# A change to a kernel

A Trainium2 kernel in raw Bass. Each change is traced through the code before it is run; then its result is given, and at the end why.

## The inputs

From the reference program:

~~~python
kernel_name = 'mk_decoder_preln_d1_seqx_r4_4657a9'
~~~

The reference program's inputs, by name, type and shape:

~~~text
x: float32 [8, 256, 512]
ctx_2048: float32 [8, 256, 512]
L0_attn_in_proj_w: float32 [10272, 512]
L0_attn_conv_w: float32 [6144, 1, 4]
L0_attn_conv_b: float32 [6144]
L0_attn_dt_bias: float32 [32]
L0_attn_A_log: float32 [32]
L0_attn_D: float32 [32]
L0_attn_norm_w: float32 [4096]
L0_attn_out_proj_w: float32 [512, 4096]
L0_ffn_gate_up_proj: float32 [4, 512, 1024]
L0_ffn_down_proj: float32 [4, 512, 512]
~~~

## The kernel

This version passes the check below. Parts that the changes do not touch are left out, as marked.

~~~python
from contextlib import ExitStack
import concourse.bass as bass
from concourse import mybir
F32 = mybir.dt.float32
F32R = mybir.dt.float32r
BF16 = mybir.dt.bfloat16
ALU = mybir.AluOpType
ACT = mybir.ActivationFunctionType
AX_X = mybir.AxisListType.X
P = 128
E = 512
KT = E // P
NB, S = 8, 256
TOK = NB * S
# ... lines 15 to 20 left out
HPG = H // G
# ... lines 22 to 25 left out
CTAPS = 4
CP = CTAPS + 1
XH = 8
XD = S // XH
# ... lines 30 to 34 left out
def after(eng, sem, value):
    if isinstance(value, int) and value <= 0:
        return
    eng.wait_ge(sem, value)
def placed(eng, value):
    return value if isinstance(value, int) else eng.snap(value)
def back(g, s, d, n):
    return g + (s - d) // n, (s - d) % n
# ... lines 43 to 76 left out
def prepare(nc, sh, half):
    n = f"p{half}_"
    with ExitStack() as ctx:
        def sb(name, shape, dt):
            return ctx.enter_context(nc.sbuf_tensor(n + name, shape, dt))
        def ps(name):
            return ctx.enter_context(nc.psum_tensor(n + name, [P, 512], F32))
# ... lines 84 to 114 left out
        hi_ok = sh.sem(n + "hi_ready")
# ... lines 116 to 129 left out
        with nc.Block() as block:
# ... lines 131 to 172 left out
            def _(dve):
# ... lines 174 to 218 left out
                for r in range(3):
# ... lines 220 to 225 left out
                    dve.tensor_scalar(rows[:, 3 + r, SEG_L:SEG_L + HALF], rows[:, r, SEG_R:SEG_R + HALF],
                                      -1.0, None, ALU.mult).then_inc(chain, 1)
# ... lines 228 to 279 left out
def state_inputs(nc, sh, half):
    n = f"b{half}_"
    NC = 2 * NQ
    with ExitStack() as ctx:
        def sb(name, shape, dt):
            return ctx.enter_context(nc.sbuf_tensor(n + name, shape, dt))
        def ps(name):
            return ctx.enter_context(nc.psum_tensor(n + name, [P, 512], F32))
        raw = sb("raw", [P, 2, KT, P], F32)
# ... lines 289 to 312 left out
        with nc.Block() as block:
            @block.sync
            def _(sp):
                def body(g):
                    for i in range(2):
                        at = placed(sp, col(g, i))
                        after(sp, w_lo_ok, 2 * g + i - 1)
                        sp.dma_start(raw[:, i, :, :], winv[:, :, bass.ds(at, P)]).then_inc(w_ld[i], 16)
# ... lines 321 to 367 left out
            def _(act):
                def split(g, i, first):
# ... lines 370 to 373 left out
                    act.activation(w_hi[:, i, :, :], raw[:, i, :, :], ACT.Copy).then_inc(w_hi_ok, 1)
# ... lines 375 to 380 left out
                def copy(g, b, first):
# ... lines 382 to 384 left out
                    act.activation(cbt[:, b, :], prod[b][:, 0:TRI], ACT.Copy).then_inc(out_ok, 1)
                def body(g, first, second=False):
                    for c in range(NC):
# ... lines 388 to 395 left out
                        act.activation(cb[:, c, :], pin[c][:, :], ACT.Identity,
                                       bias=sh.convp[:, bass.ds(j, 1), CTAPS],
                                       scale=sh.convp[:, bass.ds(j, 1), CTAPS - 1]).then_inc(tap_ok, 1)
# ... lines 399 to 413 left out
            def _(dve):
                def gated(g, c):
# ... lines 416 to 418 left out
                    dve.scalar_tensor_tensor(out=o, in0=o, scalar=1.0, in1=cb[:, c, :],
                                             op0=ALU.add, op1=ALU.mult).then_inc(bc_ok, 1)
                def body(g, first):
                    for c in range(NC):
                        j = cpar(g, c // NQ)
                        dve.wait_ge(tap_ok, NC * g + c + 1)
                        for d in range(1, CTAPS):
# ... lines 426 to 428 left out
                            dve.scalar_tensor_tensor(out=o, in0=two(pin[c][:, :])[:, :, 0:S - d],
                                                     scalar=sh.convp[:, bass.ds(j, 1), CTAPS - 1 - d], in1=o,
                                                     op0=ALU.mult, op1=ALU.add).then_inc(conv_ok, 1)
# ... lines 432 to 439 left out
def state_space(nc, sh, half):
    n = f"s{half}_"
    NS = NQ * HPG
    NT = CHUNK // P
    NSTR = 3 * HPG
    RING = 4
# ... lines 446 to 453 left out
    with ExitStack() as ctx:
        def sb(name, shape, dt):
            return ctx.enter_context(nc.sbuf_tensor(n + name, shape, dt))
        def ps(name):
            return ctx.enter_context(nc.psum_tensor(n + name, [P, 512], F32))
        raw = sb("raw", [P, RING, 512], F32)
# ... lines 460 to 481 left out
        sem = lambda name: sh.sem(n + name)
# ... lines 483 to 485 left out
        scaled, hi_ok, lo_ok = sem("o_scaled"), sem("whi_ready"), sem("wlo_ready")
# ... lines 487 to 508 left out
        def known(first, s, d):
            return not first or s >= d
# ... lines 511 to 516 left out
        with nc.Block() as block:
            @block.sync
            def _(sp):
                def load(kind, t, g):
# ... lines 521 to 526 left out
                    if kind == "w":
                        sp.dma_start(raw[:, slot, :].rearrange("p (k c) -> p k c", k=KT),
                                     winv[:, :, bass.ds(at, P)]).then_inc(raw_ld[slot], 16)
                    else:
                        sp.dma_start(raw[:, slot, :], woutv[bass.ds(at, P * E)].rearrange("(p e) -> p e", e=E)).then_inc(
                            raw_ld[slot], 16)
                def load_seg(g, j, first):
# ... lines 534 to 536 left out
                    sp.dma_start(seg[32 * j:32 * j + 6, :],
                                 sh.d_seg[bass.ds(at, 1), :, :].rearrange("h r c -> (h r) c")).then_inc(
# ... lines 539 to 543 left out
                def step(g, s, first=False, last=False, tail=False, swap=False):
# ... lines 545 to 564 left out
            def _(pe):
# ... lines 566 to 604 left out
                def step(g, s, first=False, last=False, tail=False):
# ... lines 606 to 638 left out
                    if known(first, s, 2) and not (tail and s >= 2):
                        g2, s2 = back(g, s, 2, NS)
# ... lines 641 to 654 left out
            def _(act):
                def split(kind, t, g, first):
# ... lines 657 to 659 left out
                    if kind == "w":
# ... lines 661 to 663 left out
                        act.activation(w_hi[:, t, :, :], raw[:, slot, :].rearrange("p (k c) -> p k c", k=KT),
                                       ACT.Copy).then_inc(hi_ok, 1)
                    else:
                        if not first:
                            act.wait_ge(out_ok, NT * NQ * g)
                        act.activation(raw[:, slot, :], raw[:, slot, :], ACT.Copy,
                                       scale=sh.normw[:, bass.ds(HPG * g + t, 1)]).then_inc(scaled, 1)
                        act.wait_ge(scaled, HPG * g + t + 1)
                        act.activation(o_hi[:, t, :], raw[:, slot, :], ACT.Copy).then_inc(hi_ok, 1)
                def step(g, s, first=False, last=False, tail=False):
                    k = NS * g + s
                    if not tail:
# ... lines 676 to 680 left out
                        act.activation(cb[:, :], b_hs[s % 2][:, :], ACT.Identity,
                                       bias=sh.convp[:, bass.ds(j, 1), CTAPS],
                                       scale=sh.convp[:, bass.ds(j, 1), CTAPS - 1]).then_inc(tap_ok, 1)
# ... lines 684 to 687 left out
                    if known(first, s, 1) and not (tail and s >= 1):
# ... lines 689 to 692 left out
                        act.activation(sg[:, s1 % 2, :], b_gate[:, :], ACT.Tanh, scale=0.5).then_inc(gtanh_ok, 1)
# ... lines 694 to 701 left out
                    if known(first, s, 2) and not (tail and s >= 2):
                        g2, s2 = back(g, s, 2, NS)
                        act.wait_ge(h_ok, k - 1)
                        if s2 % HPG == 0 and not first:
                            act.wait_ge(out_ok, NT * (NQ * g2 + s2 // HPG - 1))
                        act.activation(h_hi[:, s2 // HPG, s2 % HPG, :], hf[:, s2 % 2, :], ACT.Copy).then_inc(hhi_ok, 1)
                        if s2 % HPG:
                            if known(first, s, 3):
                                act.wait_ge(sum_ok, k - 2)
                            act.activation(sq[:, :], hf[:, s2 % 2, :], ACT.Square).then_inc(sq_ok, 1)
# ... lines 712 to 715 left out
            def _(pool):
                def split(kind, t, g):
                    i = nth(kind, t, g)
                    pool.wait_ge(hi_ok, i + 1)
# ... lines 720 to 724 left out
                def step(g, s, first=False, last=False, tail=False):
# ... lines 726 to 734 left out
                    if known(first, s, 2) and not (tail and s >= 2):
                        g2, s2 = back(g, s, 2, NS)
                        pool.wait_ge(hhi_ok, k - 1)
                        pool.tensor_tensor(h_lo[:, s2 // HPG, s2 % HPG, :], hf[:, s2 % 2, :],
                                           h_hi[:, s2 // HPG, s2 % HPG, :].bitcast(F32), ALU.subtract).then_inc(
                            hlo_ok, 1)
                        u2, j2 = NQ * g2 + s2 // HPG, s2 % HPG
                        if j2 == 0:
                            if known(first, s, 2 + HPG):
                                pool.wait_ge(var_ok, u2)
                            pool.tensor_tensor(sqsum[:, :], hf[:, s2 % 2, :], hf[:, s2 % 2, :], ALU.mult).then_inc(
                                sum_ok, 1)
                        else:
                            pool.wait_ge(sq_ok, (HPG - 1) * u2 + j2)
                            if known(first, s, 3):
                                pool.wait_ge(sum_ok, k - 2)
                            pool.tensor_tensor(sqsum[:, :], sqsum[:, :], sq[:, :], ALU.add).then_inc(sum_ok, 1)
                for t in range(PRE):
                    split("w", t, 0)
                walk(pool, step, NS, G, 3)
            @block.vector
            def _(dve):
                def add(s, u, i):
# ... lines 758 to 762 left out
                    dve.scalar_tensor_tensor(out=a, in0=b_out[:, :], scalar=rstd[:, i:i + 1], in1=a,
                                             op0=ALU.mult, op1=ALU.add).then_inc(acc_ok, 1)
                def step(g, s, first=False, last=False, tail=False, swap=False):
                    k = NS * g + s
                    if not tail:
                        j = head(g, s)
                        dve.wait_ge(tap_ok, k + 1)
                        for d in range(1, CTAPS):
# ... lines 771 to 773 left out
                            dve.scalar_tensor_tensor(out=o, in0=two(b_hs[s % 2][:, :])[:, :, 0:S - d],
                                                     scalar=sh.convp[:, bass.ds(j, 1), CTAPS - 1 - d], in1=o,
                                                     op0=ALU.mult, op1=ALU.add).then_inc(conv_ok, 1)
                    prev1 = known(first, s, 1) and not (tail and s >= 1)
                    if prev1:
                        g1, s1 = back(g, s, 1, NS)
                        j1, q1 = head(g1, s1), s1 // HPG
                        dve.wait_ge(turn_ok, k)
                        if known(first, s, 3):
                            dve.wait_ge(y_ok, k - 2)
                        dve.tensor_tensor(xt[:, s1 % 2, :, :], b_turn[:, :].rearrange("p (t c) -> p t c", c=P),
                                          sh.dt_half[:, bass.ds(j1, 1), q1 * NT:(q1 + 1) * NT].rearrange(
                                              "p a t -> p (a t)").unsqueeze(2).broadcast_to([P, NT, P]),
                                          ALU.mult).then_inc(xt_ok, 1)
                    if not tail:
                        dve.wait_ge(tanh_ok, k + 1)
                        dve.scalar_tensor_tensor(out=xs[:, s % 4, :], in0=xs[:, s % 4, :], scalar=1.0,
                                                 in1=cb[:, :], op0=ALU.add, op1=ALU.mult).then_inc(xs_ok, 1)
                    for u, i in tiles(EARLY, g, s, first):
                        add(s, u, i)
                    if prev1:
                        dve.wait_ge(gtanh_ok, k)
                        dve.scalar_tensor_tensor(out=sg[:, s1 % 2, :], in0=sg[:, s1 % 2, :], scalar=1.0,
                                                 in1=b_gate[:, :], op0=ALU.add, op1=ALU.mult).then_inc(sg_ok, 1)
                        dve.wait_ge(exp_ok, 2 * k)
                        m = lm[:, s1 % 2, :, :].rearrange("p b c -> p (b c)")
                        dve.tensor_tensor(m, m, cbt[:, s1, :], ALU.mult).then_inc(m_ok, 1)
                    u = stats(g, s, first)
                    if u is not None:
# ... lines 803 to 805 left out
                        dve.tensor_scalar(vare[:, :], b_var, 1.0 / (HPG * P), NORM_EPS, ALU.mult,
                                          ALU.add).then_inc(vare_ok, 1)
                    if known(first, s, 2) and not (tail and s >= 2):
                        g2, s2 = back(g, s, 2, NS)
                        j2 = head(g2, s2)
                        dve.wait_ge(y_ok, k - 1)
                        if known(first, s, 4):
                            dve.wait_ge(hlo_ok, k - 3)
                            dve.wait_ge(sum_ok, k - 3)
                        dve.scalar_tensor_tensor(out=hf[:, s2 % 2, :], in0=xs[:, s2 % 4, :],
                                                 scalar=sh.dskip[:, bass.ds(j2, 1)], in1=b_y[:, :],
                                                 op0=ALU.mult, op1=ALU.add).then_inc(skip_ok, 1)
                        dve.wait_ge(skip_ok, k - 1)
                        dve.wait_ge(sg_ok, k - 1)
                        dve.tensor_tensor(hf[:, s2 % 2, :], hf[:, s2 % 2, :], sg[:, s2 % 2, :],
                                          ALU.mult).then_inc(h_ok, 1)
                    for u, i in tiles(TILES, g, s, first):
                        add(s, u, i)
                    if first or swap:
                        dve.wait_ge(cbt_ld[s], 32 if swap else 16)
                walk(dve, step, NS, G, HPG + 2, swap=SWAP)
def finish(nc, sh, half):
    n = f"f{half}_"
    with ExitStack() as ctx:
        def sb(name, shape, dt):
            return ctx.enter_context(nc.sbuf_tensor(n + name, shape, dt))
# ... lines 832 to 835 left out
        xn = sb("xn", [P, HT, E], F32)
# ... lines 837 to 842 left out
        rows = slice(half * HALF, (half + 1) * HALF)
        with nc.Block() as block:
            @block.sync
            def _(sp):
                sp.dma_start(sh.d_x1[rows, :].rearrange("(t p) e -> p t e", p=P), sh.acc[:, :, :]).then_inc(x1_st, 16)
                for i in range(2):
                    sp.wait_ge(xn_ok, HT // 2 * (i + 1))
                    t = slice(HT // 2 * i, HT // 2 * (i + 1))
# ... lines 851 to 859 left out
            def _(dve):
                for t in range(HT):
                    dve.bn_stats(stats[:, t, :], sh.acc[:, t, :]).then_inc(stat_ok, 1)
                for t in range(HT):
                    dve.wait_ge(stat_ok, t + 1)
                    dve.bn_aggr(mv[:, t, :], stats[:, t, :]).then_inc(stat_ok, 1)
                dve.wait_ge(stat_ok, 2 * HT)
                dve.tensor_scalar(vare[:, :], mv[:, :, 1], LN_EPS, None, ALU.add).then_inc(vare_ok, 1)
                dve.wait_ge(rstd_ok, 1)
                for t in range(HT):
                    dve.tensor_scalar(xn[:, t, :], sh.acc[:, t, :], mv[:, t, 0:1], rstd[:, t:t + 1],
                                      ALU.subtract, ALU.mult).then_inc(xn_ok, 1)
def walk(eng, step, steps, rounds, tail, swap=None):
    for s in range(steps):
        step(0, s, first=True)
    start = 1
    if swap:
        with eng.Fori(1, swap) as g:
            for s in range(steps):
                step(g, s)
        for s in range(steps):
            step(swap, s, swap=True)
        start = swap + 1
    with eng.Fori(start, rounds - 1) as g:
        for s in range(steps):
            step(g, s)
    for s in range(steps):
        step(rounds - 1, s, last=True)
    for s in range(tail):
        step(rounds, s, tail=True)
def cross_attention(nc, sh):
    n = "x_"
    NS = 4
    ROUNDS = TOK // P // NS
    HH = P // XD
    NM = KT * HH
    PARTS = 3
    PK = PARTS * XD
    LOW = (2, 1)
    SCALE = float(XD) ** -0.5
    with ExitStack() as ctx:
        def sb(name, shape, dt):
# ... lines 902 to 923 stand in the diff
        hi_ok = [sem("q_hi_ready"), sem("k_hi_ready")]
        stack_ok = [sem("q_stack_ready"), sem("k_stack_ready")]
# ... lines 926 to 933 stand in the diff
            return not first or s >= d
        def landed(g, s):
            return 16 * (NS // 2 * g + s // 2 + 1)
        with nc.Block() as block:
            @block.sync
            def _(sp):
                def step(g, s, first=False, last=False, tail=False):
                    k = NS * g + s
                    if not tail:
                        at = placed(sp, k * P)
                        for w in range(2):
                            if known(first, s, 1):
                                sp.wait_ge(stack_ok[w], k)
                            rows = src[w][bass.ds(at, P), :].rearrange("(h p) e -> p h e", p=XD)
                            for c in range(PARTS):
                                sp.dma_start(raw[w][XD * c:XD * (c + 1), :, :], rows).then_inc(raw_ld[w], 16)
                    if known(first, s, 3):
                        g3, s3 = back(g, s, 3, NS)
                        to = placed(sp, (NS * g3 + s3) * P)
                        sp.wait_ge(o_ok, k - 2)
                        sp.dma_start(sh.d_x2[bass.ds(to, P), :], o[:, s3 % 2, :]).then_inc(o_st[s3 % 2], 16)
                    if known(first, s, 1) and not (tail and s >= 1):
                        g1, s1 = back(g, s, 1, NS)
                        of = placed(sp, (NS * g1 + s1) * P)
                        sp.dma_start(vt[:, s1 % 2, :, :], sh.d_ctxT.rearrange("(i p) t -> p i t", p=P)[
                            :, :, bass.ds(of, P)]).then_inc(v_ld[s1 % 2], 16)
                        sp.dma_start(x1[:, s1 % 2, :], sh.d_x1[bass.ds(of, P), :]).then_inc(x1_ld[s1 % 2], 16)
                walk(sp, step, NS, ROUNDS, 3)
                for i in range(2):
                    sp.wait_ge(o_st[i], 16 * (NS // 2 * ROUNDS))
# ... lines 964 to 972 stand in the diff
                        elif known(first, s, 1):
                            pool.wait_ge(stack_ok[1], k)
                        else:
                            pool.wait_ge(mrow_set, 1)
                        low = slice(XD * LOW[w], XD * (LOW[w] + 1))
# ... lines 978 to 984 stand in the diff
                    i, j = m // KT, m % KT
                    if m >= 3:
# ... lines 987 to 1009 stand in the diff
                                  stop=(i == KT - 1), tile_position=(0, XD * h))
                def sums(i):
                    for h in range(HH):
                        c = slice(XD * h, XD * (h + 1))
                        mm = pe.matmul(b_sum[c, :], sh.onesf[:, :], pt[:, i, h, :], start=(i == 0),
                                       stop=(i == KT - 1), tile_position=(0, XD * h))
                    mm.then_inc(pv_ok, 1)
                def step(g, s, first=False, last=False, tail=False):
                    k = NS * g + s
                    old = known(first, s, 1)
                    ps = (s - 1) % NS
# ... lines 1021 to 1032 stand in the diff
                            if m % HH == 1 and m > 2 * HH:
                                sums(m // HH - 2)
                    if old:
                        sums(KT - 2)
# ... lines 1037 to 1043 stand in the diff
                    if old:
                        values(k, g, s, first, ps, KT - 1)
                        sums(KT - 1)
                walk(pe, step, NS, ROUNDS, 1)
            @block.scalar
            def _(act):
                def high(w, h, k, s, first):
                    if h == 0:
# ... lines 1052 to 1060 stand in the diff
                            if known(first, s, 2) and h == 0:
                                act.wait_ge(pv_ok, KT * (k - 2) + i + 1)
# ... lines 1063 to 1099 stand in the diff
                        if not tail:
                            i, j = m // KT, m % KT
# ... lines 1102 to 1109 stand in the diff
                            dve.wait_ge(m_ok, k)
                        part = [mrow[:, :, :].rearrange("p j (h c) -> p j h c", c=XD)[:, :, :, r] for r in range(3)]
                        c = NPART * k
                        dve.tensor_scalar(part[0], mx[:, :, :], -1.0, None, ALU.mult).then_inc(part_ok, 1)
                        dve.wait_ge(part_ok, c + 1)
                        dve.scalar_tensor_tensor(out=mrest[:, 0, :, :], in0=mx[:, :, :], scalar=-1.0, in1=part[0],
                                                 op0=ALU.mult, op1=ALU.subtract).then_inc(part_ok, 1)
                        dve.wait_ge(part_ok, c + 2)
                        dve.tensor_copy(part[1], mrest[:, 0, :, :]).then_inc(part_ok, 1)
                        dve.wait_ge(part_ok, c + 3)
                        dve.tensor_tensor(mrest[:, 1, :, :], mrest[:, 0, :, :], part[1], ALU.subtract).then_inc(
# ... lines 1121 to 1126 stand in the diff
    n = "e_"
    NT = TOK // P
    with ExitStack() as ctx:
        def sb(name, shape, dt):
            return ctx.enter_context(nc.sbuf_tensor(n + name, shape, dt))
        stats = sb("stats", [P, NT, 6], F32)
        mv = sb("mv", [P, NT, 2], F32)
        vare = sb("vare", [P, NT], F32)
        rstd = sb("rstd", [P, NT], F32)
        xn = sb("xn", [P, 2, E], F32)
        turned = [ctx.enter_context(nc.psum_tensor(f"{n}turned{i}", [P, 512], F32)) for i in range(2)]
        x_ld = [sh.sem(f"{n}x_loaded{e}") for e in range(NE)]
        stat_ok, vare_ok, rstd_ok = sh.sem(n + "stats_done"), sh.sem(n + "variance_ready"), sh.sem(n + "rstd_ready")
        xn_ok, turn_ok = sh.sem(n + "xn_ready"), sh.sem(n + "turned_ready")
        hi_ok, lo_ok = sh.sem(n + "hi_ready"), sh.sem(n + "lo_ready")
        with nc.Block() as block:
            @block.sync
            def _(sp):
                xv = sh.d_x2.rearrange("(t p e) c -> e p t c", e=NE, p=P)
                for e in range(NE):
                    sp.dma_start(sh.x2[:, e * KT:(e + 1) * KT, :], xv[e]).then_inc(x_ld[e], 16)
            @block.gpsimd
            def _(pool):
                for e in range(NE):
                    pool.wait_ge(vare_ok, e + 1)
                    t = slice(e * KT, (e + 1) * KT)
                    pool.tensor_tensor(rstd[:, t], vare[:, t], sh.neghalf[:, 0:KT], ALU.pow).then_inc(rstd_ok, 1)
            @block.tensor
            def _(pe):
                for t in range(NT):
                    pe.wait_ge(xn_ok, t + 1)
                    after(pe, lo_ok, t - 1)
                    for k in range(KT):
                        mm = pe.transpose(turned[t % 2][:, k * P:(k + 1) * P], xn[:, t % 2, k * P:(k + 1) * P],
                                          sh.ident[:, :])
                    mm.then_inc(turn_ok, 1)
            @block.scalar
            def _(act):
                for t in range(NT):
                    act.wait_ge(turn_ok, t + 1)
                    act.activation(sh.e_hi[:, :, t * P:(t + 1) * P],
                                   turned[t % 2][:, :].rearrange("p (k c) -> p k c", k=KT), ACT.Copy).then_inc(
                        hi_ok, 1)
            @block.vector
            def _(dve):
                def lo(t):
                    dve.wait_ge(hi_ok, t + 1)
# ... lines 1174 to 1176 left out
                for t in range(NT):
                    if t % KT == 0:
# ... lines 1179 to 1186 left out
                        dve.tensor_scalar(vare[:, t:t + KT], mv[:, t:t + KT, 1], LN_EPS, None, ALU.add).then_inc(
                            vare_ok, 1)
                        dve.wait_ge(rstd_ok, e + 1)
                    after(dve, turn_ok, t - 1)
                    dve.tensor_scalar(xn[:, t % 2, :], sh.x2[:, t, :], mv[:, t, 0:1], rstd[:, t:t + 1],
                                      ALU.subtract, ALU.mult).then_inc(xn_ok, 1)
# ... lines 1193 to 1195 left out
def experts(nc, sh):
    n = "m_"
    NS = FI // P
    NSTR = 3 * NS
    with ExitStack() as ctx:
        def sb(name, shape, dt):
            return ctx.enter_context(nc.sbuf_tensor(n + name, shape, dt))
        def ps(name):
            return ctx.enter_context(nc.psum_tensor(n + name, [P, 512], F32))
        sem = lambda name: sh.sem(n + name)
        RING = 4
        raw = sb("raw", [P, RING, 512], F32)
        w_hi = sb("w_hi", [P, 2 * NS, KT, P], F32R)
        w_lo = sb("w_lo", [P, 2 * NS, KT, P], F32R)
        d_hi = sb("d_hi", [P, NS, E], F32R)
        d_lo = sb("d_lo", [P, NS, E], F32R)
# ... lines 1212 to 1216 left out
        b_g = [ps("b_g0"), ps("b_g1")]
        b_u = [ps("b_u0"), ps("b_u1")]
        b_o = [ps("b_o0"), ps("b_o1")]
        raw_ld = [sem(f"raw_loaded{i}") for i in range(RING)]
        hi_ok, lo_ok = sem("whi_ready"), sem("wlo_ready")
# ... lines 1222 to 1224 left out
        o_ok, add_ok, st_ok = sem("out_ready"), sem("added"), sem("stored")
        winv = sh.d_gu.rearrange("e (k p) c -> e p k c", p=P)
        def known(first, s, d):
            return not first or s >= d
        with nc.Block() as block:
            @block.sync
            def _(sp):
                def tile(g, t):
                    i = NSTR * g + t
                    if not isinstance(g, int) or i >= RING:
                        sp.wait_ge(lo_ok, i - RING + 1)
                    if t < 2 * NS:
                        c = (t // 2) * P + (t % 2) * FI
                        sp.dma_start(raw[:, t % RING, :].rearrange("p (k c) -> p k c", k=KT),
                                     winv[bass.ds(g, 1), :, :, c:c + P].rearrange("e p k c -> (e p) k c")).then_inc(
                            raw_ld[t % RING], 16)
                    else:
                        r = (t - 2 * NS) * P
                        sp.dma_start(raw[:, t % RING, :], sh.d_down[bass.ds(g, 1), r:r + P, :].rearrange(
# ... lines 1244 to 1260 left out
            def _(pe):
                def down(g, s):
# ... lines 1263 to 1265 left out
                    for i in range(NS):
                        after(pe, add_ok, NS * g + i - 1)
                        t = slice(i * P, (i + 1) * P)
# ... lines 1269 to 1272 left out
                        mm.then_inc(o_ok, 1)
                def expert(g):
                    for s in range(NS):
                        k = NS * g + s
                        for half, (bank, ok) in enumerate(((b_g, g_ok), (b_u, u_ok))):
                            pe.wait_ge(lo_ok, NSTR * g + 2 * s + half + 1)
                            after(pe, mid_ok, k - 1)
                            w = 2 * s + half
                            for m, (a, b) in enumerate(((w_hi, sh.e_hi), (w_hi, sh.e_lo), (w_lo, sh.e_hi))):
                                for j in range(KT):
                                    mm = pe.matmul(bank[s % 2][:, :], a[:, w, j, :],
                                                   b[:, j, bass.ds(g * CHUNK, CHUNK)],
# ... lines 1285 to 1292 left out
            def _(act):
                def split(g, t):
                    i = NSTR * g + t
                    act.wait_ge(raw_ld[t % RING], 16 * (NSTR // RING * g + t // RING + 1))
                    if t < 2 * NS:
                        if g:
                            act.wait_ge(u_ok if t % 2 else g_ok, NS * (g - 1) + t // 2 + 1)
                        act.activation(w_hi[:, t, :, :], raw[:, t % RING, :].rearrange("p (k c) -> p k c", k=KT),
                                       ACT.Copy).then_inc(hi_ok, 1)
                    else:
                        if g:
                            act.wait_ge(o_ok, NS * g)
                        act.activation(d_hi[:, t - 2 * NS, :], raw[:, t % RING, :], ACT.Copy).then_inc(hi_ok, 1)
                for t in range(2 * NS):
                    split(0, t)
                for g in range(NE):
                    for s in range(NS):
# ... lines 1310 to 1312 left out
                        act.activation(tg[:, :], b_g[s % 2][:, :], ACT.Tanh, scale=0.5).then_inc(tanh_ok, 1)
                        act.wait_ge(mid_ok, k + 1)
                        if g >= 2:
                            act.wait_ge(o_ok, NS * (g - 1))
                        act.activation(i_hi[:, g % 2, s, :], mid[:, s % 2, :], ACT.Copy, scale=0.5).then_inc(
# ... lines 1318 to 1328 left out
            def _(pool):
                for g in range(NE):
                    for t in range(NSTR):
                        pool.wait_ge(hi_ok, NSTR * g + t + 1)
# ... lines 1333 to 1340 left out
            def _(dve):
                def add(g):
                    for i in range(NS):
                        dve.wait_ge(o_ok, NS * g + i + 1)
                        a = sh.x2[:, g * KT + i, :]
                        dve.tensor_tensor(a, b_o[i % 2][:, :], a, ALU.add).then_inc(add_ok, 1)
                for g in range(NE):
                    for s in range(NS):
# ... lines 1349 to 1351 left out
                        dve.scalar_tensor_tensor(out=act_g[:, :], in0=tg[:, :], scalar=1.0, in1=b_g[s % 2][:, :],
                                                 op0=ALU.add, op1=ALU.mult).then_inc(silu_ok, 1)
# ... lines 1354 to 1356 left out
                        dve.tensor_tensor(mid[:, s % 2, :], act_g[:, :], b_u[s % 2][:, :], ALU.mult).then_inc(
# ... lines 1358 to 1365 left out
def program(nc, x, ctx, ctxT, winT, conv, dtb, alog, D, normw, woutT, gu, down, out):
    with ExitStack() as ec:
        sh = Shared()
        taken = []
        def sem(name):
            taken.append(nc.alloc_semaphore(name=name))
            return taken[-1]
# ... lines 1373 to 1377 left out
        sh.sem = sem
        def keep(stack, name, shape, dt):
            return stack.enter_context(nc.sbuf_tensor(name, shape, dt))
        sh.d_x, sh.d_ctx, sh.d_ctxT, sh.d_winT, sh.d_conv = x, ctx, ctxT, winT, conv
        sh.d_dtb, sh.d_alog, sh.d_D, sh.d_normw, sh.d_woutT = dtb, alog, D, normw, woutT
        sh.d_gu, sh.d_down, sh.d_out = gu, down, out
        sh.d_seg = nc.dram_tensor("seg_rows", (H, 6, SEG_W), BF16, kind="Internal").ap()
        sh.d_cbt = nc.dram_tensor("cbt_rows", (G, P, 4 * TRI), F32, kind="Internal").ap()
        sh.d_x1 = nc.dram_tensor("x1_rows", (TOK, E), F32, kind="Internal").ap()
        sh.d_qn = nc.dram_tensor("query_rows", (TOK, E), F32, kind="Internal").ap()
        sh.d_x2 = nc.dram_tensor("x2_rows", (TOK, E), F32, kind="Internal").ap()
        sh.ident = keep(ec, "ident", [P, P], F32)
        sh.ident_b = keep(ec, "ident_b", [P, P], BF16)
        sh.mask = keep(ec, "mask", [P, P], BF16)
        sh.onesf = keep(ec, "onesf", [P, XD], F32)
        sh.ones_b = keep(ec, "ones_b", [P, P], BF16)
        sh.neghalf = keep(ec, "neghalf", [P, HT], F32)
        sh.convp = keep(ec, "convp", [P, (INNER + 2 * G * P) // P, CP], F32)
        sh.normw = keep(ec, "normw", [P, H], F32)
        sh.dskip = keep(ec, "dskip", [P, H], F32)
# ... lines 1398 to 1452 left out
~~~

## The check

Each version is built for the chip and then run in the instruction-level simulator with its race detector on. The run must end, and the outputs must be finite and agree with the reference within bounds. A version can fail by a data race, a semaphore race, a deadlock, NaN or inf, wrong values, a read of memory that it has not written, or a refusal by the build. The simulator fills memory that was never written with NaN and refuses most reads of bytes that still belong to an earlier tile.

## Change 1, to the kernel above

~~~diff
--- before.py
+++ after.py
@@ -902,22 +902,23 @@
             return ctx.enter_context(nc.sbuf_tensor(n + name, shape, dt))
         sem = lambda name: sh.sem(n + name)
         raw = [sb("raw_q", [PK, HH, E], F32), sb("raw_k", [PK, HH, E], F32)]
-        stack = [sb("stack_q", [PK, NS, HH, E], F32R), sb("stack_k", [PK, NS, HH, E], F32R)]
+        stack = [sb("stack_q", [P, NS, HH, E], F32R), sb("stack_k", [P, NS, HH, E], F32R)]
         vt = sb("vt", [P, 2, KT, P], F32)
         x1 = sb("x1", [P, 2, E], F32)
         pt = sb("pt", [P, KT, HH, E], F32)
         mx = sb("mx", [P, KT, HH], F32)
         mrest = sb("mrest", [P, 2, KT, HH], F32)
         mrow = sb("mrow", [P, KT, P], BF16)
-        nm = sb("nm", [P, 2, E], BF16)
+        ssum = sb("ssum", [P, E], F32)
         rsum = sb("rsum", [P, E], F32)
+        pv = sb("pv", [P, E], F32)
         o = sb("o", [P, 2, E], F32)
         b_s = [ctx.enter_context(nc.psum_tensor(f"{n}b_s{i}", [P, 512], F32)) for i in range(3)]
         b_t = [ctx.enter_context(nc.psum_tensor(f"{n}b_t{i}", [P, 512], F32)) for i in range(2)]
         b_m = ctx.enter_context(nc.psum_tensor(n + "b_m", [P, KT, P], BF16))
         b_pv = ctx.enter_context(nc.psum_tensor(n + "b_pv", [P, 512], F32))
         b_sum = ctx.enter_context(nc.psum_tensor(n + "b_sum", [P, 512], F32))
-        mrow_set = sem("max_rows_cleared")
+        mrow_set, ones_set = sem("max_rows_cleared"), sem("stack_ones_set")
         raw_ld = [sem("raw_q_loaded"), sem("raw_k_loaded")]
         v_ld = [sem("v_loaded0"), sem("v_loaded1")]
         x1_ld = [sem("x1_loaded0"), sem("x1_loaded1")]
@@ -926,8 +927,10 @@
         s_ok, max_ok, part_ok = sem("scores_ready"), sem("maxima_ready"), sem("max_part_chain")
         m_ok, nm_ok = sem("max_turned"), sem("max_rows_ready")
         t_ok, exp_ok, pv_ok = sem("scores_t_ready"), sem("exp_ready"), sem("pv_ready")
-        recip_ok, scaled_ok, o_ok, o_st = sem("sums_inverted"), sem("values_scaled"), sem("o_ready"), \
-            [sem("o_stored0"), sem("o_stored1")]
+        read_ok, recip_ok, scaled_ok, o_ok = sem("values_read"), sem("sums_inverted"), sem("values_scaled"), \
+            sem("o_ready")
+        o_st = [sem("o_stored0"), sem("o_stored1")]
+        NREC = 8
         NPART = 5
         src = [sh.d_qn, sh.d_ctx]
         def known(first, s, d):
@@ -964,9 +967,24 @@
             @block.gpsimd
             def _(pool):
                 pool.memset(mrow[:, :, :], 0.0).then_inc(mrow_set, 1)
+                def scale(g, s, k, first):
+                    g2, s2 = back(g, s, 2, NS)
+                    p2 = s2 % 2
+                    pool.wait_ge(recip_ok, NREC * (k - 1))
+                    if not first:
+                        pool.wait_ge(o_st[p2], landed(g - 1, s))
+                    pool.tensor_tensor(o[:, p2, :], pv[:, :], rsum[:, :], ALU.mult).then_inc(scaled_ok, 1)
+                    pool.wait_ge(scaled_ok, k - 1)
+                    pool.wait_ge(x1_ld[p2], landed(g2, s2))
+                    pool.tensor_tensor(o[:, p2, :], o[:, p2, :], x1[:, p2, :], ALU.add).then_inc(o_ok, 1)
                 def step(g, s, first=False, last=False, tail=False):
                     k = NS * g + s
+                    if tail:
+                        scale(g, s, k, first)
+                        return
                     for w in range(2):
+                        if w and known(first, s, 2):
+                            scale(g, s, k, first)
                         pool.wait_ge(hi_ok[w], HH * (k + 1))
                         if w:
                             pool.wait_ge(stack_ok[0], k + 1)
@@ -978,7 +996,7 @@
                         st = stack[w][low, s, :, :]
                         pool.tensor_tensor(st, raw[w][low, :, :], st.bitcast(F32), ALU.subtract).then_inc(
                             stack_ok[w], 1)
-                walk(pool, step, NS, ROUNDS, 0)
+                walk(pool, step, NS, ROUNDS, 2)
             @block.tensor
             def _(pe):
                 def maxima(k, s, first, m):
@@ -987,23 +1005,23 @@
                         pe.wait_ge(max_ok, NM * k + m - 2)
                     elif m == 0 and known(first, s, 1):
                         pe.wait_ge(max_ok, NM * k)
-                    pe.matmul(b_s[m % 3][:, :], stack[0][:, s, i, j * P:(j + 1) * P], stack[1][:, s, i, :],
+                    pe.matmul(b_s[m % 3][:, :], stack[0][0:PK, s, i, j * P:(j + 1) * P], stack[1][0:PK, s, i, :],
                               start=True, stop=True).then_inc(s_ok, 1)
                 def scores(k, s, first, ps, m):
                     i, h = m // HH, m % HH
+                    if i == 0:
+                        pe.wait_ge(nm_ok, HH * (k - 1) + h + 1)
                     if known(first, s, 2) or m >= 2:
                         pe.wait_ge(exp_ok, NM * (k - 1) + m - 1)
                     pe.matmul(b_t[m % 2][:, :], stack[1][:, ps, h, i * P:(i + 1) * P], stack[0][:, ps, h, :],
-                              start=True, stop=False)
-                    pe.matmul(b_t[m % 2][:, :], sh.ones_b[XD * h:XD * (h + 1), :],
-                              nm[XD * h:XD * (h + 1), ps % 2, :], start=False, stop=True).then_inc(t_ok, 1)
+                              start=True, stop=True).then_inc(t_ok, 1)
                 def values(k, g, s, first, ps, i):
                     pe.wait_ge(exp_ok, NM * (k - 1) + HH * (i + 1))
                     if i == 0:
                         g1, s1 = back(g, s, 1, NS)
                         pe.wait_ge(v_ld[s1 % 2], landed(g1, s1))
                         if known(first, s, 2):
-                            pe.wait_ge(scaled_ok, k - 1)
+                            pe.wait_ge(read_ok, 2 * (k - 1))
                     for h in range(HH):
                         c = slice(XD * h, XD * (h + 1))
                         pe.matmul(b_pv[c, :], vt[:, ps % 2, i, c], pt[:, i, h, :], start=(i == 0),
@@ -1021,12 +1039,12 @@
                     if not tail:
                         for w in range(2):
                             pe.wait_ge(stack_ok[w], k + 1)
+                        if first and s == 0:
+                            pe.wait_ge(ones_set, 1)
                     for m in range(NM):
                         if not tail:
                             maxima(k, s, first, m)
                         if old:
-                            if m == 0:
-                                pe.wait_ge(nm_ok, k)
                             scores(k, s, first, ps, m)
                             if m % HH == HH - 1 and m > HH:
                                 values(k, g, s, first, ps, m // HH - 1)
@@ -1037,7 +1055,7 @@
                     if not tail:
                         pe.wait_ge(part_ok, NPART * (k + 1))
                         if known(first, s, 1):
-                            pe.wait_ge(nm_ok, k)
+                            pe.wait_ge(nm_ok, HH * k)
                         for j in range(KT):
                             mm = pe.transpose(b_m[:, j, :], mrow[:, j, :], sh.ident_b[:, :])
                         mm.then_inc(m_ok, 1)
@@ -1052,9 +1070,18 @@
                         act.wait_ge(raw_ld[w], 16 * PARTS * (k + 1))
                         if known(first, s, NS):
                             act.wait_ge(t_ok, NM * (k - NS + 1))
-                    act.activation(stack[w][:, s % NS, h, :], raw[w][:, h, :], ACT.Copy).then_inc(hi_ok[w], 1)
+                    act.activation(stack[w][0:PK, s % NS, h, :], raw[w][:, h, :], ACT.Copy).then_inc(hi_ok[w], 1)
+                def readout(k):
+                    act.wait_ge(pv_ok, KT * (k - 1))
+                    if not isinstance(k, int) or k > 2:
+                        act.wait_ge(scaled_ok, k - 2)
+                    act.activation(ssum[:, :], b_sum[:, :], ACT.Copy).then_inc(read_ok, 1)
+                    act.activation(pv[:, :], b_pv[:, :], ACT.Copy).then_inc(read_ok, 1)
                 def step(g, s, first=False, last=False, tail=False):
                     k = NS * g + s
+                    if tail and s == 1:
+                        readout(k)
+                        return
                     for m in range(NM):
                         i, h = m // HH, m % HH
                         if known(first, s, 1):
@@ -1063,37 +1090,26 @@
                             act.wait_ge(t_ok, NM * (k - 1) + m + 1)
                             act.activation(pt[:, i, h, :], b_t[m % 2][:, :], ACT.Exp, scale=SCALE).then_inc(
                                 exp_ok, 1)
+                        if m == 0 and known(first, s, 2):
+                            readout(k)
                         if m % 2 and not tail and not (last and s == NS - 1):
                             high(m // (NM // 2), m // 2 % HH, k + 1, s + 1, first)
                     if not tail:
                         act.wait_ge(m_ok, k + 1)
-                        if known(first, s, 2):
-                            act.wait_ge(t_ok, NM * (k - 1))
-                        act.activation(nm[:, s % 2, :], b_m[:, :, :].rearrange("p j c -> p (j c)"),
-                                       ACT.Copy).then_inc(nm_ok, 1)
+                        for h in range(HH):
+                            act.activation(stack[0][PK:, s, h, :], b_m[XD * h:XD * (h + 1), :, :].rearrange(
+                                "p j c -> p (j c)"), ACT.Copy).then_inc(nm_ok, 1)
                 for w in range(2):
                     for h in range(HH):
                         high(w, h, 0, 0, True)
-                walk(act, step, NS, ROUNDS, 1)
+                walk(act, step, NS, ROUNDS, 2)
             @block.vector
             def _(dve):
-                def scale(g, s, k, first, part):
-                    g2, s2 = back(g, s, 2, NS)
-                    p2 = s2 % 2
-                    if part < KT:
-                        if part == 0:
-                            dve.wait_ge(pv_ok, KT * (k - 1))
-                        c = slice(part * P, (part + 1) * P)
-                        dve.reciprocal(rsum[:, c], b_sum[:, c]).then_inc(recip_ok, 1)
-                    elif part == KT:
-                        dve.wait_ge(recip_ok, KT * (k - 1))
-                        if not first:
-                            dve.wait_ge(o_st[p2], landed(g - 1, s))
-                        dve.tensor_tensor(o[:, p2, :], b_pv[:, :], rsum[:, :], ALU.mult).then_inc(scaled_ok, 1)
-                    elif part == KT + 1:
-                        dve.wait_ge(scaled_ok, k - 1)
-                        dve.wait_ge(x1_ld[p2], landed(g2, s2))
-                        dve.tensor_tensor(o[:, p2, :], o[:, p2, :], x1[:, p2, :], ALU.add).then_inc(o_ok, 1)
+                def invert(k, piece):
+                    if piece == 0:
+                        dve.wait_ge(read_ok, 2 * k - 3)
+                    c = slice(piece * E // NREC, (piece + 1) * E // NREC)
+                    dve.reciprocal(rsum[:, c], ssum[:, c]).then_inc(recip_ok, 1)
                 def step(g, s, first=False, last=False, tail=False):
                     k = NS * g + s
                     for m in range(NM):
@@ -1102,8 +1118,8 @@
                             dve.wait_ge(s_ok, NM * k + m + 1)
                             dve.tensor_reduce(mx[:, j, i:i + 1], b_s[m % 3][:, :], AX_X, ALU.max).then_inc(
                                 max_ok, 1)
-                        if known(first, s, 2):
-                            scale(g, s, k, first, m)
+                        if known(first, s, 2) and 1 <= m <= NREC:
+                            invert(k, m - 1)
                     if not tail:
                         dve.wait_ge(max_ok, NM * (k + 1))
                         if known(first, s, 1):
@@ -1121,6 +1137,7 @@
                             part_ok, 1)
                         dve.wait_ge(part_ok, c + 4)
                         dve.tensor_copy(part[2], mrest[:, 1, :, :]).then_inc(part_ok, 1)
+                dve.memset(stack[1][PK:, :, :, :], 1.0).then_inc(ones_set, 1)
                 dve.wait_ge(mrow_set, 1)
                 walk(dve, step, NS, ROUNDS, 2)
 def expert_inputs(nc, sh):
~~~

### Trace

1. The hunks in order, with XD = 256/8 = 32, HH = 4, KT = 4, NM = 16, PK = 96, NS = 4, ROUNDS = 4.
- Allocation: `stack_q`/`stack_k` go from 96 to 128 partitions; `nm` goes, `ssum` and `pv` arrive; `ones_set` is new.
- Semaphores: `read_ok` is new and `NREC = 8`.
- Pool: `scale` moves here, between w = 0 and w = 1; the walk tail becomes 2.
- PE: maxima read rows 0:96; scores become one 128-row matmul; waits change on `nm_ok`, `read_ok` and `ones_set`.
- ACT: `high` writes rows 0:96; `readout` copies b_sum to `ssum` and b_pv to `pv`; max rows go to `stack[0][PK:]`; tail 2.
- DVE: `scale` becomes `invert` in eight pieces at m = 1..8; a memset of `stack[1][PK:]` is added.

2. Space. Taking partitions 96..127 into `stack` adds no bytes per partition, since fewer partitions still reserve the bytes on all 128. `nm` was 2·512·2 = 2048 B; `ssum` plus `pv` are 4096 B. Growth is 2 KiB, and the total cannot be formed from the printed lines.

3. Is the folded max term right? The transpose puts `mrow[:, j, 32h+c]` on b_m row 32h+c, with parts in c = 0..2. ACT copies rows 32h..32h+31 to `stack[0][96:128, s, h, :]`, and `stack[1][96:128]` is 1.0. The contraction adds the same sum that `sh.ones_b` times `nm` gave. PSUM bf16 reads are legal on ScalarE, and the write is to SBUF. The memset writes float32r on VectorE; the Trainium skill does not say whether that dtype is accepted, so a small doubt about the build stays open.

4. Are the new rows written before being read? `ones_set` is raised by the memset, and PE does `pe.wait_ge(ones_set, 1)` at step 0, ahead of all later matmuls. For max rows, step k waits `HH * (k - 1) + h + 1` at i = 0. With k = 1, h = 0 that is 1, the first copy of step 0; with k = 16, h = 3 it is 64, the last copy of step 15. The transpose waits `HH * k`, all copies of the previous step. These close. Pool's `low` slices lie inside rows 0:96, so they miss the ones.

5. Counts of the readout. `readout(k)` first runs at k = 2 and raises `read_ok` to 2; after `readout(k)` it is 2(k-1). PE's `values` at i = 0 waits `read_ok` 2(k-1), before b_pv is overwritten at m = 7 and b_sum at m = 9. `invert` waits 2k-3, which is the ssum copy. `readout` waits `scaled_ok` k-2, raised by scale of step k-1, so `pv`, `ssum` and `rsum` are free. The counts agree.

6. Is `pv` ordered before Pool reads it? Of `scale`'s waits only `recip_ok` bears on `pv`, and the inverts wait only for the first of the two ACT copies. In a non-tail step the eighth invert sits at m = 8, after `s_ok` of maxima 8, which PE issues after its m = 7 wait on `read_ok` 2(k-1). That orders `pv`. In the tail, k = 16, DVE has no `s_ok` waits: piece 0 waits `read_ok` 29, and Pool proceeds on `recip_ok` 120. Neither DVE nor Pool waits for 30, the pv copy. The `o_st[0]` wait of `landed(3, 0)` = 112 concerns the store of index 12. k = 17 is the same with 31 and 32. This is an unordered read of `pv`, if the run gets there.

7. Does the schedule get there? Pool's step now reads
`if w and known(first, s, 2): scale(g, s, k, first)`, ahead of the w = 1 subtraction, which raises `stack_ok[1]`. Each step raises each `stack_ok[w]` once: step 0 to 1, step 1 to 2. At k = 2, w = 0 waits `hi_ok[0]` 12, filled by ACT in step 1, and raises `stack_ok[0]` to 3. Then `scale` starts with `pool.wait_ge(recip_ok, NREC * (k - 1))`, which is 8. `stack_ok[1]` is still 2.

8. Who raises `recip_ok` to 8? Only `invert(2, ·)` in DVE step 2, for `1 <= m <= NREC`. DVE is in order. At m = 0 it meets the wait `s_ok, NM * k + m + 1` = 33, with `not tail` true. PE gives 32 in steps 0 and 1, so the 33rd is maxima m = 0 of PE step 2.

9. Can PE step 2 start? Before its m loop it does `pe.wait_ge(stack_ok[w], k + 1)` for both w, so it needs `stack_ok[1]` to reach 3. That increment is Pool's w = 1 subtraction of step 2, queued behind `scale`. So Pool waits for DVE, DVE for PE and PE for Pool.

10. Could another increment break the cycle? `stack_ok[1]` cannot be one ahead: Pool's w = 0 waits `stack_ok[1], k` and w = 1 waits `stack_ok[0], k + 1`, consistent with one increment a step; SP's reload waits `stack_ok[w], k`. `recip_ok` has no other source now that the old DVE block is gone. Even without DVE's m = 0 wait, piece 0 needs `read_ok` 1 from `readout(2)`, which ACT issues only after exp m = 0 of step 2. That exp waits `t_ok` 17, again a PE step 2 product. A second cycle passes through ACT.

11. Was this cycle present before? The old `scale` was on DVE and Pool had nothing between its two subtractions, so `stack_ok[1]` = 3 did not depend on PE step 2. The cycle comes from placing the call before w = 1.

12. Do steps 0 and 1 finish first? Neither calls `scale` or `readout`, because `known(True, 0, 2)` and `known(True, 1, 2)` are false. PE step 1 runs scores, values and sums with `stack_ok` at 2, raised freely. Pool can run into step 2 early and block in `scale`; it would do so in any interleaving. ACT stops before exp m = 0 of step 2, DVE at `s_ok` 33 and PE at `stack_ok[1]` 3. SP then has nothing that can free them.

13. Weighing. The circular wait at k = 2 holds on every schedule and precedes the tail race on `pv` of step 6, which is never reached. The only earlier threat is a build refusal of the float32r memset, for which no printed line speaks. The forecast is that the cross-attention stops at its third token tile in a deadlock.

Verdict before the run: it deadlocks (chance of passing: 3 in 100).

### Result

The version was refused by the build.

~~~text
AssertionError: memset: ap has dtype dt.float32r, which MEMSET cannot write (the compiler back end fails NEFF generation with NCC_IXCG864, an ISA check); memset a float32 bitcast of the access pattern instead, ap.bitcast(dt.float32), which fills it with the constant's float32 bits (a float32r matmul truncates the low 12 mantissa bits of whatever the tile holds)
  line 1426, in program: phase(cross_attention)
  line 1391, in phase: build(nc, sh, *which)
  line 1106, in cross_attention: @block.vector
  line 1140, in _: dve.memset(stack[1][PK:, :, :, :], 1.0).then_inc(ones_set, 1)
~~~

## Trying a fix

Step 3 left open whether VectorE may memset `dt.float32r`; the message's MEMSET refusal, at line 1140, answers for `stack[1][PK:, :, :, :]`. A float32 bitcast keeps the same 1.0. Steps 9 and 6 name what would follow: Pool needs `scale` after both subtractions, and a `read_ok` wait for `pv`.

~~~diff
--- before.py
+++ after.py
@@ -972,4 +972,5 @@
                     p2 = s2 % 2
                     pool.wait_ge(recip_ok, NREC * (k - 1))
+                    pool.wait_ge(read_ok, 2 * (k - 1))
                     if not first:
                         pool.wait_ge(o_st[p2], landed(g - 1, s))
@@ -984,6 +985,4 @@
                         return
                     for w in range(2):
-                        if w and known(first, s, 2):
-                            scale(g, s, k, first)
                         pool.wait_ge(hi_ok[w], HH * (k + 1))
                         if w:
@@ -997,4 +996,6 @@
                         pool.tensor_tensor(st, raw[w][low, :, :], st.bitcast(F32), ALU.subtract).then_inc(
                             stack_ok[w], 1)
+                    if known(first, s, 2):
+                        scale(g, s, k, first)
                 walk(pool, step, NS, ROUNDS, 2)
             @block.tensor
@@ -1138,5 +1139,5 @@
                         dve.wait_ge(part_ok, c + 4)
                         dve.tensor_copy(part[2], mrest[:, 1, :, :]).then_inc(part_ok, 1)
-                dve.memset(stack[1][PK:, :, :, :], 1.0).then_inc(ones_set, 1)
+                dve.memset(stack[1][PK:, :, :, :].bitcast(F32), 1.0).then_inc(ones_set, 1)
                 dve.wait_ge(mrow_set, 1)
                 walk(dve, step, NS, ROUNDS, 2)
~~~

The bitcast meets the dtype rule, and 1.0 survives float32r truncation. At k = 2 both `stack_ok` reach 3 before `scale` waits, so PE can start. `readout(k)` needs only `scaled_ok` k-2, from the step before, and `read_ok` 2(k-1) orders `pv` in the tail too. Allocation was passed before the refusal. What remains is a second build rule on the rows at partition 96, or a race through a left-out line. Chance of passing: 85 in 100.

The patched version failed with a data race.

~~~text
RaceCondition: Serialization hazard (Pool instruction with Q7 core 4 reading SBUF partitions 64-79 then Pool instruction with Q7 core 0 reading SBUF partitions 64-79): the earlier instruction is Pool instruction #546 and engine Pool is only synchronized with Pool instructions through #545 when the current instruction issues; two Q7 cores both reading, or both writing, the same 16 SBUF partitions at the same time can corrupt data and hang the Pool engine (seen on trn2 hardware). Make the Pool engine wait for the earlier instruction's completion before it issues the current one.
Earlier instruction:
I-12024 :  PL TensorTensor wait:S[x_x1_loaded0]>=16 out=[dt.float32@x_o_set:[[1024, 128], [1, 512]]] in=[dt.float32@x_o_set:[[1024, 128], [1, 512]], dt.float32@x_x1_set:[[1024, 128], [1, 512]]] op=AluOpType.add  update:S[x_o_ready]++1
Current instruction:
[cut]
~~~

### A second try, on top of the first

The build refusal is gone, and Pool reaches its first `scale`, so a fault those hid now shows. Instruction #546 is the `ALU.add` of token 0 at k = 2, over 128 partitions, where core 4 reads 64-79. The current instruction is cut. In program order it is the w = 0 subtraction of k = 3: `LOW[0]` = 2 gives rows 64:96, and core 0 serves 64-79. Its wait, `stack_ok[1]` at k, counts a subtraction before the add, so it orders only through #545. Moving `scale` to Pool set this off. Pool must wait for `o_ok` k-1 after the add; the end of `scale` covers every caller. The opposite pair, w = 1 on rows 32:64 and then the multiply, is already ordered: `recip_ok` follows PE step k, which waited `stack_ok[1]` at k+1.

~~~diff
--- before.py
+++ after.py
@@ -979,4 +979,5 @@
                     pool.wait_ge(x1_ld[p2], landed(g2, s2))
                     pool.tensor_tensor(o[:, p2, :], o[:, p2, :], x1[:, p2, :], ALU.add).then_inc(o_ok, 1)
+                    pool.wait_ge(o_ok, k - 1)
                 def step(g, s, first=False, last=False, tail=False):
                     k = NS * g + s
~~~

At k = 2 the add raises `o_ok` to 1, which is k-1, and each later `scale` adds one, up to 16 at k = 17. Pool waits only for its own increment, so no cycle forms. The two subtractions of a step are already split by `stack_ok[0]` k+1, and rows 32:64 and 64:96 share no partitions between steps. A later race in the loop rounds or a numeric bound is the remaining risk. Chance of passing: 88 in 100.

The patched version passed the check.

The run confirms that the four repairs together (the bitcast, the later `scale`, the `read_ok` wait and the `o_ok` wait) pass the check; the patched version was not run on a chip. No run tested the later `scale` or the `read_ok` wait alone. The patch cures the faults, giving up `scale` between the subtractions and overlap after the add. A wait before w = 0 would also serve. "`readout(k)` needs only `scaled_ok` k-2" is false: it also waits `pv_ok`. The second try wrongly credits the `stack_ok[1]` wait with the order through #545: that wait counts only the w = 1 subtraction, and #545, the multiply, is ordered by the `scaled_ok` wait before the add. The first forecast's "left-out line" was wrong too: the race lies in printed lines.

## Why change 1 failed

MEMSET cannot write a float32r output, a rule of the builder that its message gives; the check stands for one in the compiler back end. Before the change nothing memset `stack`: its float32r data came from `ACT.Copy` and Pool subtractions, and the ones came from `sh.ones_b`.

The second fault has its own rule. Pool's cores are counted from an operand's start partition, and consecutive Pool instructions do not hold the cores against each other. Two whose start partitions differ can put two cores both reading, or both writing, the same 16 partitions, so a completion wait or an explicit drain must part them. Before the change the two subtractions of a step were Pool's only repeated work, and `stack_ok` waits parted them; the 128-partition multiply and add ran on VectorE.

On a chip. The build refuses this version, so no program exists and nothing reaches a chip.

The trace in hindsight. Step 13 is where it went wrong. Step 3 had noticed that "The memset writes float32r on VectorE" and left the doubt open; step 13 set it aside because "no printed line speaks". Absence of a line was treated as low risk, although a build refusal precedes every deadlock in the simulator.

The printed code gave the pieces: `sb("stack_k", [P, NS, HH, E], F32R)` together with a memset that lacks a bitcast. The other memset among the cross-attention lines, `pool.memset(mrow[:, :, :], 0.0)`, writes BF16, so it gave no support.

Steps 7 to 10 recount the cycle correctly, and the tail race on `pv` in step 6 also stands for the failing code; neither was run. The patched version calls `scale` after both subtractions and adds `pool.wait_ge(read_ok, 2 * (k - 1))`, which close them.

The trace also followed Pool only through its semaphore counts. It did not compare the start partitions of `o` and `x1` with those of the `low` slices. In the failing version the add before the w = 1 subtraction on rows 32:64 carries the same hazard that the second run reported.

To carry over. When a change adds a memset, check the tile's declared dtype against what MEMSET can write: a float32r access pattern is refused, and its float32 bitcast serves. Rank such an open build question ahead of any runtime deadlock, since the build is met first. When a change moves work to Pool, compare the start partitions of neighbouring Pool instructions and put a completion wait between those whose cores would meet on the same partitions.
